# A change to a kernel

A Trainium2 kernel in raw Bass. Each change is traced through the code before it is run; then its result is given, and at the end why.

## The inputs

From the reference program:

~~~python
kernel_name = 'mk_xattn_ffn_d1_seqx_r4_5a5a89'
~~~

The reference program's inputs, by name, type and shape:

~~~text
x: float32 [4, 512, 256]
ctx_1024: float32 [4, 512, 256]
L0_xattn_Wq: float32 [256, 256]
L0_xattn_bq: float32 [256]
L0_xattn_Wk: float32 [256, 256]
L0_xattn_bk: float32 [256]
L0_xattn_Wv: float32 [256, 256]
L0_xattn_bv: float32 [256]
L0_xattn_Wo: float32 [256, 256]
L0_xattn_bo: float32 [256]
L0_ffn_w1: float32 [1024, 256]
L0_ffn_b1: float32 [1024]
L0_ffn_w2: float32 [256, 1024]
L0_ffn_b2: float32 [256]
~~~

## The kernel

This version passes the check below. Parts that the changes do not touch are left out, as marked.

~~~python
from contextlib import ExitStack
import concourse.bass as bass
from concourse import mybir
ALU = mybir.AluOpType
ACT = mybir.ActivationFunctionType
AX = mybir.AxisListType
F32 = mybir.dt.float32
F32R = mybir.dt.float32r
BF16 = mybir.dt.bfloat16
P = 128
B, S, D = 4, 512, 256
H, DH = 16, 16
F = 1024
REACH = 64
EPS = 1e-5
BIG = 3.0e38
C = D // P
TT = S // P
FC = F // P
QB = 32
NB = S // QB
WB = 2 * REACH // QB + 1
WIN = WB * QB
UNITS = 4
HU = H // UNITS
PER_BANK = 3
NWIN = UNITS * NB
STEPS = -(-NWIN // PER_BANK)
AHEAD = 3
RING = 6
TPAD = REACH // QB
TJ = NB + 2 * TPAD
SCALE = DH ** -0.5
C_IDENT, C_QUAD, C_HEAD, C_DELTA, C_EDGE = 0, 128, 256, 264, 296
C_END = C_EDGE + 2 * QB
def windows_of(t):
    return [(n // NB, n % NB, n - PER_BANK * t)
            for n in range(PER_BANK * t, min(PER_BANK * (t + 1), NWIN))]
def runs_of(t):
    out = []
    for u, j, slot in windows_of(t):
        if out and out[-1][0] == u:
            out[-1][2] += 1
        else:
            out.append([u, j, 1, slot])
    return out
def finished_blocks(t):
    out = []
    for u, j, n, _ in runs_of(t):
        before = max(0, j - TPAD)
        after = NB if j + n == NB else max(0, j + n - TPAD)
        if after > before:
            out.append((u, before, after))
    return out
def last_step(u):
    return (NB * (u + 1) - 1) // PER_BANK
class Banks:
    def __init__(self, names):
        self.place, self.uses = {}, [0] * 8
        for name, i in names:
            self.place[name] = (i, self.uses[i])
            self.uses[i] += 1
T1_AT = (12, 15)
FILL_AT = {STEPS: ("k", 0), STEPS + 1: ("q", 0), STEPS + 2: ("q", 1)}
HALF = S // 2
def bank_uses(prefetch, attention=True, weights=False):
    next_scores = [(("scores of next", t), t) for t in range(AHEAD)]
    if not attention:
        return Banks([(("k", 0), 3), (("norm1_t", 0), 5), (("norm1_t", 1), 0), (("k", 1), 4),
                      (("q", 0), 1), (("v", 0), 5)] + next_scores + [(("q", 1), 3), (("v", 1), 4)])
    names = []
    for t in range(STEPS + AHEAD + 1):
        if AHEAD <= t < STEPS:
            names.append((("scores", t), t % RING))
        for u in range(UNITS):
            if t - AHEAD - 1 == (NB * u) // PER_BANK:
                names.append((("context", u), 6 + u % 2))
        if prefetch and t in T1_AT:
            names.append((("norm1_t", T1_AT.index(t)), (t + 2) % RING))
        if prefetch and t in FILL_AT:
            names.append((FILL_AT[t], t % RING))
    names += [(("k", 1), 1), (("v", 0), 2)] * prefetch + [("alpha1", 3)] * weights
    names += [(("attn_out", i), (4, 5, 3, 0)[i]) for i in range(TT)]
    names += [(("v", 1), 1)] * prefetch + [("alpha2", 5)] * weights
    names += next_scores * prefetch
    names += [(("norm2_t", 0), 3), (("norm2_t", 1), 4)]
    names += [(("hidden", i), (5, 3, 4)[i % 3]) for i in range(FC)]
    return Banks(names + [(("ffn_out", i), 6 + i) for i in range(2)])
DVE_OWN = 60
def xattn_ffn_kernel(nc, x, ctx_t, wq_t, wk_t, wv_t, wo_t, w1_t, w2_t, cols, rows, consts, out):
    START, FIRST = bank_uses(True, attention=False), bank_uses(True, weights=True)
    LOOP, LAST = bank_uses(True), bank_uses(False)
    with ExitStack() as ctx:
        def sb(name, shape, dt=F32):
            return ctx.enter_context(nc.sbuf_tensor(name, shape, dt))
        def sem(name):
            return ctx.enter_context(nc.semaphore(name))
        bank = [ctx.enter_context(nc.psum_tensor(f"bank{i}", [P, 512], F32)) for i in range(8)]
# ... lines 99 to 106 left out
        x1_b2 = raw[:, 3 * S:5 * S].rearrange("p (t d) -> p t d", t=TT)
# ... lines 108 to 113 left out
        alpha2 = sb("alpha2", [P, D])
# ... lines 115 to 121 left out
        ones = sb("ones", [P, P])
# ... lines 123 to 125 left out
        ident = const[:, C_IDENT:C_IDENT + P]
# ... lines 127 to 135 left out
        norm1 = sb("norm1", [P, TT, D])
        norm1_t = sb("norm1_t", [P, C, S])
# ... lines 138 to 153 left out
        norm2 = sb("norm2", [P, TT, D])
        n2_hi = sb("n2_hi", [P, C, S], F32R)
        n2_lo = sb("n2_lo", [P, C, S], F32R)
# ... lines 157 to 166 left out
        y_free = sem("y_free")
# ... lines 168 to 171 left out
        filled = [sem(f"filled{i}") for i in range(8)]
        emptied = [sem(f"emptied{i}") for i in range(8)]
# ... lines 174 to 183 left out
        x1_b2_ready = sem("x1_b2_ready")
        stats2_ready, rstd2_ready, norm2_ready = sem("stats2_ready"), sem("rstd2_ready"), sem("norm2_ready")
        n2_hi_ready = sem("n2_hi_ready")
        hid_hi_ready, hid_lo_ready = sem("hid_hi_ready"), sem("hid_lo_ready")
        y_ready = sem("y_ready")
        def part(tile_ap, offset, *dims):
            return bass.AP(tile_ap.tensor, tile_ap.offset + offset, [tile_ap.ap[0], *dims])
        def uses_before(plan, b, name):
            if name[0] == "scores" and name[1] < AHEAD:
                name = ("scores of next", name[1])
                if plan is FIRST:
                    plan = START
                else:
                    plan, b, name = of_last_row(plan, b, name)
            i, n = plan.place[name]
            if plan is START:
                return i, n
            if plan is FIRST:
                return i, START.uses[i] + n
            return i, (b - 1) * LOOP.uses[i] + (START.uses[i] + FIRST.uses[i] + n)
        def of_last_row(plan, b, name):
            i, _ = LOOP.place[name]
            assert FIRST.place[name] == LOOP.place[name] and FIRST.uses[i] == LOOP.uses[i]
            return LOOP, b - 1, name
        def wait_filled(eng, plan, b, name):
            i, before = uses_before(plan, b, name)
            eng.wait_ge(filled[i], before + 1)
            return i
        def wait_read(eng, plan, b, name):
            i, before = uses_before(plan, b, name)
            eng.wait_ge(emptied[i], before + 1)
        class Own:
            def __init__(self, eng, done):
                self.eng, self.done, self.base, self.n = eng, done, 0, 0
            def mark(self, ins):
                self.n += 1
                return ins.then_inc(self.done, 1)
            def wait(self):
                self.eng.wait_ge(self.done, self.base + self.n)
            def enter(self, base):
                self.base, self.n = base, 0
        def tokens(dram, offset):
            return bass.AP(dram.tensor, offset, [[D, P], [P * D, TT], [1, D]])
        def features(dram, offset):
            return bass.AP(dram.tensor, offset, [[S, P], [P * S, C], [1, S]])
        block = ctx.enter_context(nc.Block())
        @block.sync
        def _(sp):
            def load_weights(tile, dram, loaded):
                sp.dma_start(tile, dram.rearrange("(c p) n -> p c n", p=P)).then_inc(loaded, 16)
            sp.dma_start(x_in[:, :, :], tokens(x, 0)).then_inc(x_loaded, 16)
            sp.dma_start(ctx_in[:, :, :], features(ctx_t, 0)).then_inc(ctx_loaded, 16)
            load_weights(wq[:, :, :], wq_t, wq_loaded)
            load_weights(wv[:, :, :], wv_t, wv_loaded)
            sp.dma_start(bo_row[:, :], rows[0:1, :].partition_broadcast(P)).then_inc(rows_loaded, 16)
            sp.dma_start(b2_row[:, :], rows[1:2, :].partition_broadcast(P)).then_inc(rows_loaded, 16)
            load_weights(w1, w1_t, w12_loaded)
            load_weights(w2, w2_t, w12_loaded)
            load_weights(wo[:, :, :], wo_t, wo_loaded)
            def load_row(next_row, rows_done, projected):
                sp.wait_ge(x_bo_ready, rows_done)
                sp.wait_ge(norm1_ready, rows_done)
                sp.dma_start(x_in[:, :, :], tokens(x, next_row)).then_inc(x_loaded, 16)
                sp.wait_ge(v_ready, projected)
                sp.dma_start(ctx_in[:, :, :], features(ctx_t, next_row)).then_inc(ctx_loaded, 16)
            load_row(S * D, 1, C)
            with sp.Fori(1, B - 1) as b:
                next_row = sp.snap(b * (S * D) + S * D)
                rows_done, projected = sp.snap(b + 1), sp.snap(C * b + C)
                load_row(next_row, rows_done, projected)
        @block.gpsimd
        def _(pool):
            own = Own(pool, pool_done)
            def rstd(stats_ready, made, ready, mv, dst, tiles):
                pool.wait_ge(stats_ready, made)
                own.mark(pool.tensor_tensor(dst[:, tiles], mv[:, tiles, 1], eps[:, tiles], ALU.add))
                own.wait()
                pool.tensor_tensor(dst[:, tiles], dst[:, tiles], minus_half[:, tiles],
                                   ALU.pow).then_inc(ready, 1)
            def add_row(dst, src, row, ready):
                pool.tensor_tensor(dst, src, part(row[:, :], 0, [0, TT], [1, D]), ALU.add).then_inc(ready, 1)
            def k_diag_odd(plan, b, m):
                wait_read(pool, plan, b, ("k", m))
                for p in range(HU):
                    dst = k_diag[:, 2 * m + 1, :, QB * p:QB * (p + 1)]
                    keys = k_t[:, m, :].rearrange("r (j k) -> r j k", k=QB)
                    mask = head_mask[:, 2 * p + 1:2 * p + 2]
                    if p == 0:
                        i = pool.tensor_tensor(dst, keys, part(mask, 0, [0, NB], [0, QB]), ALU.mult)
                    else:
                        i = pool.tensor_scalar(dst, keys, mask, 1.0, ALU.mult, ALU.mult)
                i.then_inc(k_diag_pool, 1)
            def add_bv(b, m, half):
                pool.wait_ge(ctx_raw_ready, 2 * C * b + (2 * m + half + 1))
                q = slice(HALF * half, HALF * (half + 1))
                pool.tensor_tensor(attn_t[:, m, q], num[:, m, q], part(bv[:, m:m + 1], 0, [0, HALF]),
                                   ALU.add).then_inc(attn_ready, 1)
            def iteration(plan, b):
                prefetch = plan is not LAST
                if prefetch:
                    rstd(stats1_ready, b + 2, rstd1_ready, mv1, rstd1, slice(0, TT))
                for m in range(C):
                    for half in range(2):
                        add_bv(b, m, half)
                for half in range(2):
                    rstd(stats2_ready, 2 * b + (half + 1), rstd2_ready, mv2, rstd2,
                         slice(TT // 2 * half, TT // 2 * (half + 1)))
                if prefetch:
                    k_diag_odd(plan, b, 0)
                wait_read(pool, plan, b, ("attn_out", TT - 1))
                if plan is FIRST:
                    wait_filled(pool, plan, b, "alpha2")
                add_row(x1_b2, x1[:, :, :], b2_row, x1_b2_ready)
                if prefetch:
                    k_diag_odd(plan, b, 1)
                    add_row(x_bo[:, :, :], x_in[:, :, :], bo_row, x_bo_ready)
            pool.memset(minus_half[:, :], -0.5)
            pool.memset(eps[:, :], EPS)
            pool.memset(ones[:, :], 1.0).then_inc(ones_ready, 1)
            pool.memset(v_ones[:, 0:UNITS // 2, :, :], 0.0).then_inc(zeros_ready, 1)
            pool.wait_ge(ones_ready, 1)
# ... lines 305 to 320 left out
        def _(act):
            def copy_norm1_t(plan, b, c):
                i = wait_filled(act, plan, b, ("norm1_t", c))
                act.activation(norm1_t[:, c, :], bank[i][:, :], ACT.Identity).then_inc(emptied[i], 1)
            def upper_norm1(plan, b, c):
                i = wait_filled(act, plan, b, ("norm1_t", c))
                act.activation(norm1_hi[:, c, :], bank[i][:, :], ACT.Identity).then_inc(norm1_hi_ready, 1)
            def upper_ctx(plan, b, c):
                if c == 0:
                    act.wait_ge(ctx_loaded, 16 * b + 32)
                    if plan is not FIRST:
                        for i in range(2):
                            wait_filled(act, *of_last_row(plan, b, ("ffn_out", i)))
                act.activation(ctx_hi[:, c, :], ctx_in[:, c, :], ACT.Identity).then_inc(ctx_hi_ready, 1)
            def project_bias(plan, b, kind, m):
                dst, bias = {"q": (q_dst, bq), "k": (k_dst, bk)}[kind]
                i = wait_filled(act, plan, b, (kind, m))
                act.activation(dst[m], bank[i][:, :], ACT.Identity, bias=bias[:, m:m + 1]).then_inc(emptied[i], 1)
            q_dst = [q_t[:, m, REACH:REACH + S] for m in range(C)]
            k_dst = [k_t[:, m, :] for m in range(C)]
            def exp_step(plan, b, t):
                act.wait_ge(shifted, b * STEPS + (t + 1))
                i, _ = uses_before(plan, b, ("scores", t))
                w = WIN * len(windows_of(t))
                act.activation(probs[:, t % 3, :, :].rearrange("p a b -> p (a b)")[:, 0:w],
                               bank[i][:, 0:w], ACT.Exp, scale=SCALE).then_inc(emptied[i], 1)
            def num_den(plan, b, u, half):
                m, r = u // 2, 64 * (u % 2)
                q = slice(HALF * half, HALF * (half + 1))
                i = wait_filled(act, plan, b, ("context", u))
                if u == 2:
                    act.wait_ge(ctx_raw_ready, 2 * C * b + (half + 1))
                act.activation(num[r:r + 64, m, q], bank[i][r:r + 64, q], ACT.Identity)
                act.activation(den[r:r + 64, q], bank[i][64 - r:128 - r, q],
                               ACT.Identity).then_inc(emptied[i] if half else half_read, 1)
            def sign_or_size(n, size):
                if n == 0:
                    act.wait_ge(w12_loaded, 32)
                w = raw[:, C * F // 2 * n:C * F // 2 * (n + 1)]
                sign = (sign1, sign2)[n // 2][:, :, :].rearrange("p a b -> p (a b)")
                if size:
                    act.wait_ge(signs_ready, n + 1)
                    act.activation(w, w, ACT.Abs).then_inc(abs_ready, 1)
                else:
                    act.activation(sign[:, C * F // 2 * (n % 2):C * F // 2 * (n % 2 + 1)], w,
                                   ACT.Sign).then_inc(signs_ready, 1)
            def iteration(plan, b):
                prefetch = plan is not LAST
                for t in range(STEPS + 2):
                    if prefetch and t + AHEAD in T1_AT:
                        upper_norm1(plan, b, T1_AT.index(t + AHEAD))
                    if t < STEPS:
                        exp_step(plan, b, t)
                    if prefetch and t + AHEAD in FILL_AT:
                        project_bias(plan, b, *FILL_AT[t + AHEAD])
                    for u in range(UNITS):
                        if t == last_step(u) + 2:
                            num_den(plan, b, u, 0)
                            num_den(plan, b, u, 1)
                    if plan is FIRST and t in (3, 4, 5):
                        i = t - 3
                        act.activation(w_hi[:, i, :, :], (wq, wk, wv)[i][:, :, :],
                                       ACT.Identity).then_inc(w_hi_ready, 1)
                    if prefetch and t in (9, 10):
                        upper_ctx(plan, b, t - 9)
                    if plan is FIRST and 8 <= t < 16:
                        sign_or_size((t - 8) // 2, t % 2 == 1)
                    if plan is not FIRST and t == 6:
                        act.wait_ge(y_ready, b)
                        act.dma_start(tokens(out, (b - 1) * (S * D)), y[:, :, :]).then_inc(y_free, 16)
                if prefetch:
                    project_bias(plan, b, "k", 1)
                act.activation(wait_slot[:, 1:2], ones[:, 0:1], ACT.Gelu)
                for c in range(C):
                    i = wait_filled(act, plan, b, ("norm2_t", c))
                    act.activation(n2_hi[:, c, :], bank[i][:, :], ACT.Identity).then_inc(n2_hi_ready, 1)
                if plan is FIRST:
                    wait_read(act, plan, b, "alpha1")
                for i in range(FC):
                    k = wait_filled(act, plan, b, ("hidden", i))
                    act.activation(hid[:, i % 3, :], bank[k][:, :], ACT.Gelu, bias=b1[:, i:i + 1],
                                   scale=alpha1[:, i:i + 1]).then_inc(emptied[k], 1)
                    wait_read(act, plan, b, ("hidden", i))
                    act.activation(hid_hi[:, i % 3, :], hid[:, i % 3, :],
                                   ACT.Identity).then_inc(hid_hi_ready, 1)
            act.dma_start(wk[:, :, :], wk_t.rearrange("(c p) n -> p c n", p=P)).then_inc(wk_loaded, 16)
            act.dma_start(const[:, :], consts).then_inc(const_loaded, 16)
            act.dma_start(col[:, :], cols).then_inc(const_loaded, 16)
            act.wait_ge(ones_ready, 1)
            act.activation(wait_slot[:, 1:2], ones[:, 0:1], ACT.Exp)
            act.wait_ge(const_loaded, 32)
            project_bias(START, 0, "k", 0)
            for c in range(C):
                copy_norm1_t(START, 0, c)
            project_bias(START, 0, "k", 1)
            act.wait_ge(tables_ready, 1)
            for m in range(C):
                project_bias(START, 0, "q", m)
            act.sem_inc(y_free, 16)
            iteration(FIRST, 0)
            with act.Fori(1, B - 1) as b:
                iteration(LOOP, b)
            iteration(LAST, B - 1)
            act.wait_ge(y_ready, B)
            act.dma_start(tokens(out, (B - 1) * S * D), y[:, :, :]).then_inc(y_free, 16)
            act.wait_ge(y_free, 16 * B + 16)
        @block.vector
        def _(dve):
            own = Own(dve, dve_done)
            def statistics(src, stats, mv, stats_ready, tiles):
                for t in tiles:
                    own.mark(dve.bn_stats(stats[:, t, :], src[:, t, :]))
                own.wait()
                dve.memset(wait_slot[:, 0:1], 0.0)
                for t in tiles:
                    i = dve.bn_aggr(mv[:, t, :], stats[:, t, :])
                i.then_inc(stats_ready, 1)
            def normalize(src, mv, rstd, dst, rstd_ready, made, ready, tiles):
                dve.wait_ge(rstd_ready, made)
                for t in tiles:
                    i = dve.tensor_scalar(dst[:, t, :], src[:, t, :], mv[:, t, 0:1], rstd[:, t:t + 1],
                                          ALU.subtract, ALU.mult)
                i.then_inc(ready, 1)
            def k_diag_even(plan, b, m, heads):
                wait_read(dve, plan, b, ("k", m))
                for p in heads:
                    i = dve.tensor_scalar(
                        k_diag[:, 2 * m, :, QB * p:QB * (p + 1)],
                        k_t[:, m, :].rearrange("r (j k) -> r j k", k=QB),
                        head_mask[:, 2 * p:2 * p + 1], None, ALU.mult)
                if HU - 1 in heads:
                    i.then_inc(k_diag_dve, 1)
            def v_transpose(plan, b, m):
                i = wait_filled(dve, plan, b, ("v", m))
                dve.transpose(v_t[:, m, :], bank[i][:, :]).then_inc(emptied[i], 1)
            def v_ones_set(m):
                dve.wait_ge(zeros_ready, m + 1)
                for u in (2 * m, 2 * m + 1):
                    dve.tensor_copy(part(v_ones[:, u, 0, 64 * (1 - u % 2):], 0, [P, NB], [DH, HU], [1, DH]),
                                    part(const[:, C_QUAD:], 0, [0, NB], [QB, HU], [0, DH]))
            def v_place(plan, b, m, heads):
                wait_read(dve, plan, b, ("v", m))
                for p in heads:
                    r = slice(QB * p, QB * (p + 1))
                    dst = v_ones[r, 2 * m, 0, DH * p:DH * (p + 1)]
                    i = dve.tensor_copy(
                        part(dst, 0, [NB * P + 64, 2], [P, NB], [1, DH]),
                        v_t[r, m, :].rearrange("k (j s d) -> k s j d", j=NB, s=2))
                if HU - 1 in heads:
                    i.then_inc(v_ready, 1)
            def step_max(plan, b, t, rows_on=0):
                i = wait_filled(dve, plan, b, (("scores", "scores of next")[rows_on], t))
                for u, j, n, slot in runs_of(t):
                    own.mark(dve.tensor_reduce(
# ... lines 475 to 492 left out
            def reciprocal(q):
                own.mark(dve.reciprocal(den[:, q], den[:, q]))
            def divide(m, half):
                own.wait()
                q = slice(HALF * half, HALF * (half + 1))
                dve.tensor_tensor(num[:, m, q], num[:, m, q], den[:, q], ALU.mult).then_inc(ctx_raw_ready, 1)
            def wait_num_den(plan, b, m, half):
                if half:
                    wait_read(dve, plan, b, ("context", 2 * m))
                    wait_read(dve, plan, b, ("context", 2 * m + 1))
                else:
                    dve.wait_ge(half_read, UNITS * b + (2 * m + 2))
            def mean_size(plan, name, dst, count):
                i = wait_filled(dve, plan, 0, name)
                dve.tensor_scalar(dst[:, :], bank[i][:, 0:dst.shape[1]], 1.0 / count, None,
                                  ALU.mult).then_inc(emptied[i], 1)
            def residual(plan, b, i):
                k = wait_filled(dve, plan, b, ("attn_out", i))
                dve.tensor_tensor(x1[:, i, :], bank[k][:, 0:D], x_bo[:, i, :], ALU.add).then_inc(emptied[k], 1)
            def statistics2(plan, b, half):
                tiles = range(TT // 2 * half, TT // 2 * (half + 1))
                for i in tiles:
                    wait_read(dve, plan, b, ("attn_out", i))
                statistics(x1, stats2, mv2, stats2_ready, tiles)
            def scale_out(plan, b, i):
                k = wait_filled(dve, *of_last_row(plan, b, ("ffn_out", i)))
                dve.tensor_tensor(norm2[:, 2 * i:2 * i + 2, :], bank[k][:, :].rearrange("p (t d) -> p t d", d=D),
                                  part(alpha2[:, :], 0, [0, 2], [1, D]), ALU.mult).then_inc(emptied[k], 1)
            def finish_row(plan, b):
                for i in range(2):
                    wait_read(dve, *of_last_row(plan, b, ("ffn_out", i)))
                dve.wait_ge(x1_b2_ready, b)
                dve.wait_ge(y_free, 16 * b)
                dve.tensor_tensor(y[:, :, :], norm2[:, :, :], x1_b2[:, :, :], ALU.add).then_inc(y_ready, 1)
            def iteration(plan, b):
                prefetch = plan is not LAST
                recip_at = (last_step(1) + AHEAD + 3, last_step(1) + AHEAD + 5)
                if plan is not FIRST:
                    for i in range(2):
                        scale_out(plan, b, i)
                for t in range(AHEAD, STEPS):
                    step_max(plan, b, t)
                    if plan is not FIRST and t == 4:
                        finish_row(plan, b)
                    if prefetch and t == (8 if plan is FIRST else 5):
                        dve.wait_ge(x_loaded, 16 * b + 32)
                        statistics(x_in, stats1, mv1, stats1_ready, range(TT))
                    if prefetch and t == (10 if plan is FIRST else 7):
                        normalize(x_in, mv1, rstd1, norm1, rstd1_ready, b + 2, norm1_ready, range(TT))
                    if prefetch and t - 1 in T1_AT:
                        c = T1_AT.index(t - 1)
                        i, _ = uses_before(plan, b, ("norm1_t", c))
                        dve.wait_ge(norm1_hi_ready, C * b + (c + 1))
                        dve.tensor_tensor(norm1_lo[:, c, :], bank[i][:, :], norm1_hi[:, c, :].bitcast(F32),
                                          ALU.subtract).then_inc(emptied[i], 1)
                    if prefetch and t in (14, 15):
                        c = t - 14
                        dve.wait_ge(ctx_hi_ready, C * b + (c + 1))
                        dve.tensor_tensor(ctx_lo[:, c, :], ctx_in[:, c, :], ctx_hi[:, c, :].bitcast(F32),
                                          ALU.subtract).then_inc(ctx_lo_ready, 1)
                    if plan is FIRST and t in (18, 19, 20):
                        i = t - 18
                        dve.wait_ge(w_hi_ready, i + 1)
                        dve.tensor_tensor(w_lo[:, i, :, :], (wq, wk, wv)[i][:, :, :],
                                          w_hi[:, i, :, :].bitcast(F32), ALU.subtract).then_inc(w_lo_ready, 1)
                    if plan is FIRST and t in (4, 5):
                        k_diag_even(START, 0, 1, range(2 * t - 8, 2 * t - 6))
# ... lines 560 to 563 left out
                    for half in range(2):
                        for piece in range(2):
                            if t == recip_at[half] + piece:
                                if piece == 0:
                                    wait_num_den(plan, b, 0, half)
                                q0 = HALF * half + HALF // 2 * piece
                                reciprocal(slice(q0, q0 + HALF // 2))
                                if piece == 1:
                                    divide(0, half)
                if prefetch:
                    k_diag_even(plan, b, 0, range(HU))
                for half in range(2):
                    wait_num_den(plan, b, 1, half)
                    reciprocal(slice(HALF * half, HALF * (half + 1)))
                    divide(1, half)
                dve.wait_ge(x_bo_ready, b + 1)
                halves = (range(TT // 2), range(TT // 2, TT))
                if plan is FIRST:
                    mean_size(plan, "alpha1", alpha1, D)
                for i in halves[0]:
                    residual(plan, b, i)
                statistics2(plan, b, 0)
                for i in halves[1]:
                    residual(plan, b, i)
                normalize(x1, mv2, rstd2, norm2, rstd2_ready, 2 * b + 1, norm2_ready, halves[0])
                statistics2(plan, b, 1)
                if prefetch:
                    v_transpose(plan, b, 0)
                    v_transpose(plan, b, 1)
                normalize(x1, mv2, rstd2, norm2, rstd2_ready, 2 * b + 2, norm2_ready, halves[1])
                if plan is FIRST:
                    mean_size(plan, "alpha2", alpha2, F)
                for c in range(C):
                    i, _ = uses_before(plan, b, ("norm2_t", c))
                    dve.wait_ge(n2_hi_ready, C * b + (c + 1))
                    dve.tensor_tensor(n2_lo[:, c, :], bank[i][:, :], n2_hi[:, c, :].bitcast(F32),
                                      ALU.subtract).then_inc(emptied[i], 1)
                for i in range(FC):
                    if prefetch:
                        heads = range(0, 2) if i in (3, 6) else range(2, HU)
                        if i < AHEAD:
                            step_max(plan, b, i, 1)
                        elif i < 5:
                            v_place(plan, b, 0, heads)
                        elif i == 5:
                            k_diag_even(plan, b, 1, range(HU))
                        else:
                            v_place(plan, b, 1, heads)
                    dve.wait_ge(hid_hi_ready, b * FC + (i + 1))
                    dve.tensor_tensor(hid_lo[:, i % 3, :], hid[:, i % 3, :], hid_hi[:, i % 3, :].bitcast(F32),
                                      ALU.subtract).then_inc(hid_lo_ready, 1)
            dve.memset(part_max[:, :, :, :], -BIG)
            dve.memset(max_diag[:, :, :].bitcast(F32), 0.0)
# ... lines 617 to 623 left out
            dve.tensor_copy(edge16[:, :, :].rearrange("p a b -> p (a b)"),
                            const[:, C_EDGE:C_END]).then_inc(tables_ready, 1)
            normalize(x_in, mv1, rstd1, norm1, rstd1_ready, 1, norm1_ready, range(TT))
            k_diag_even(START, 0, 0, range(HU))
            v_ones_set(0)
            v_transpose(START, 0, 0)
            step_max(START, -1, 0, 1)
            step_max(START, -1, 1, 1)
            step_max(START, -1, 2, 1)
            v_place(START, 0, 0, range(HU))
            v_transpose(START, 0, 1)
            iteration(FIRST, 0)
            before = own.n
            with dve.Fori(1, B - 1) as b:
                own.enter((b - 1) * DVE_OWN + before)
                iteration(LOOP, b)
                assert own.n == DVE_OWN, own.n
            own.enter((B - 2) * DVE_OWN + before)
            iteration(LAST, B - 1)
            for i in range(2):
                scale_out(LAST, B, i)
            finish_row(LAST, B)
        @block.tensor
        def _(pe):
            def take(plan, b, name):
                i, before = uses_before(plan, b, name)
                if not (isinstance(before, int) and before == 0):
                    pe.wait_ge(emptied[i], before)
                return i
            def keep_busy(n):
                for _ in range(n):
                    pe.matmul(bank[1][:, 0:P], ones[:, :], ones[:, :], start=True, stop=True)
            def transpose_norm(plan, b, kind, src, c, tiles=range(TT)):
                i, _ = uses_before(plan, b, (kind, c))
                if 0 in tiles:
                    take(plan, b, (kind, c))
                for t in tiles:
                    ins = pe.transpose(bank[i][:, P * t:P * (t + 1)], src[:, t, P * c:P * (c + 1)], ident)
                if TT - 1 in tiles:
                    ins.then_inc(filled[i], 1)
            def project(plan, b, kind, m):
                i = take(plan, b, (kind, m))
                half = slice(P * m, P * (m + 1))
                if plan is START:
                    w, src = {"q": (wq, norm1_t), "k": (wk, ctx_in), "v": (wv, ctx_in)}[kind]
                    passes = [(w[:, c, half], src[:, c, :]) for c in range(C)]
                else:
                    n = ("q", "k", "v").index(kind)
                    hi, lo = (norm1_hi, norm1_lo) if kind == "q" else (ctx_hi, ctx_lo)
                    passes = [(w[:, n, c, half], src[:, c, :]) for c in range(C)
                              for w, src in ((w_hi, hi), (w_lo, hi), (w_hi, lo))]
                for k, (w, src) in enumerate(passes):
                    ins = pe.matmul(bank[i][:, :], w, src, start=(k == 0), stop=(k == len(passes) - 1))
                ins.then_inc(filled[i], 1)
            def scores(plan, b, t, rows_on=0):
                i = take(plan, b, (("scores", "scores of next")[rows_on], t))
                b = b + rows_on
                n = len(windows_of(t))
                pe.matmul(part(bank[i][:, 0:1], 0, [WIN, n], [WIN - QB, 2], [1, QB]), ident16[:, :],
                          part(edge16[:, 0, 0:1], 0, [0, n], [QB, 2], [1, QB]),
                          start=True, stop=False, skip_group_check=True)
                for u, j, slot in windows_of(t):
                    if j == 0 and u % 2 == 0:
                        pe.wait_ge(k_diag_dve, C * b + (u // 2 + 1))
                    if j == 0 and u % 2 == 1:
                        pe.wait_ge(k_diag_pool, C * b + (u // 2 + 1))
                    w0 = 1 if j < TPAD else 0
                    w1_ = WB - 1 if j >= NB - TPAD else WB
                    ins = pe.matmul(bank[i][:, WIN * slot + QB * w0:WIN * slot + QB * w1_],
                                    k_diag[:, u, j, :], q_t[:, u // 2, QB * (j + w0):QB * (j + w1_)],
                                    start=False, stop=False, skip_group_check=True)
                ins.then_inc(filled[i], 1)
            def shift(plan, b, t):
                i, _ = uses_before(plan, b, ("scores", t))
                u, j, _ = windows_of(t)[-1]
                last = NB * u + min(j + 2 * TPAD, NB - 1)
                pe.wait_ge(max_ready, b * STEPS + (last // PER_BANK + 1))
                for u, j, n, slot in runs_of(t):
                    ins = pe.matmul(bank[i][:, WIN * slot:WIN * (slot + n)], quad_ones[:, :],
                                    part(max_diag[:, u % 2, QB * j:QB * j + 1], 0, [QB, n], [1, WIN]),
                                    start=False, stop=True, skip_group_check=True)
                ins.then_inc(shifted, 1)
            def context(plan, b, t):
                wait_read(pe, plan, b, ("scores", t))
                for u, j, slot in windows_of(t):
                    if j == 0:
# ... lines 710 to 717 left out
                    if j == NB - 1:
                        ins.then_inc(filled[i], 1)
            def attention_out(plan, b, i):
                pe.wait_ge(attn_ready, 2 * C * b + (2 * C - 1 + i // (TT // 2)))
                k = take(plan, b, ("attn_out", i))
                for m in range(C):
                    ins = pe.matmul(bank[k][:, 0:D], attn_t[:, m, P * i:P * (i + 1)], wo[:, m, :],
                                    start=(m == 0), stop=(m == C - 1))
                ins.then_inc(filled[k], 1)
            def sums_of_sizes(plan, which):
                k = take(plan, 0, which)
                pe.wait_ge(abs_ready, 2 if which == "alpha1" else 4)
                for i in range(FC):
                    if which == "alpha1":
                        for c in range(C):
                            ins = pe.matmul(bank[k][:, i:i + 1], w1[:, c, P * i:P * (i + 1)], ones[:, 0:1],
                                            start=(c == 0), stop=(c == C - 1))
                    else:
                        ins = pe.matmul(bank[k][:, 0:D], ones[:, :], w2[:, i, :],
                                        start=(i == 0), stop=(i == FC - 1))
                ins.then_inc(filled[k], 1)
            def hidden(plan, b, i):
                k = take(plan, b, ("hidden", i))
                for half in (n2_hi, n2_lo):
                    for c in range(C):
                        if i == 0 and half is n2_hi:
                            pe.wait_ge(n2_hi_ready, C * b + (c + 1))
                        if i == 0 and half is n2_lo:
                            wait_read(pe, plan, b, ("norm2_t", c))
                        ins = pe.matmul(bank[k][:, :], sign1[:, c, P * i:P * (i + 1)], half[:, c, :],
                                        start=(c == 0 and half is n2_hi),
                                        stop=(c == C - 1 and half is n2_lo))
                ins.then_inc(filled[k], 1)
            def ffn_out(plan, b, i):
                for half in (hid_hi, hid_lo):
                    pe.wait_ge(hid_hi_ready if half is hid_hi else hid_lo_ready, b * FC + (i + 1))
                    for t in range(TT):
                        k, _ = uses_before(plan, b, ("ffn_out", t // 2))
                        if i == 0 and t % 2 == 0 and half is hid_hi:
                            take(plan, b, ("ffn_out", t // 2))
                        ins = pe.matmul(bank[k][:, D * (t % 2):D * (t % 2 + 1)],
                                        half[:, i % 3, P * t:P * (t + 1)], sign2[:, i, :],
                                        start=(i == 0 and t % 2 == 0 and half is hid_hi),
                                        stop=(i == FC - 1 and half is hid_lo), skip_group_check=True)
                        if i == FC - 1 and t % 2 and half is hid_lo:
                            ins.then_inc(filled[k], 1)
            def iteration(plan, b):
                prefetch = plan is not LAST
                for t in range(AHEAD, STEPS + AHEAD + 1):
                    if AHEAD <= t < STEPS:
                        scores(plan, b, t)
                    if prefetch and t in T1_AT:
                        if t == T1_AT[0]:
                            pe.wait_ge(norm1_ready, b + 2)
                        transpose_norm(plan, b, "norm1_t", norm1, T1_AT.index(t))
                    if prefetch and t in FILL_AT:
                        if t == STEPS:
                            for c in range(C):
                                wait_read(pe, plan, b, ("norm1_t", c))
                            pe.wait_ge(ctx_lo_ready, C * b + C)
                            if plan is FIRST:
                                pe.wait_ge(w_lo_ready, 3)
                        project(plan, b, *FILL_AT[t])
                    if t > AHEAD:
                        context(plan, b, t - AHEAD - 1)
                    if AHEAD <= t < STEPS + AHEAD:
                        shift(plan, b, t - AHEAD)
                if plan is FIRST:
                    pe.wait_ge(wo_loaded, 16)
                if prefetch:
                    project(plan, b, "k", 1)
                    project(plan, b, "v", 0)
                if plan is FIRST:
                    sums_of_sizes(plan, "alpha1")
                if plan is LAST:
                    keep_busy(14)
                for i in range(TT):
                    attention_out(plan, b, i)
                if plan is LAST:
                    keep_busy(8)
                if prefetch:
                    project(plan, b, "v", 1)
                if plan is FIRST:
                    sums_of_sizes(plan, "alpha2")
                if prefetch:
                    scores(plan, b, 0, 1)
                for half in range(2):
                    if half and prefetch:
                        for t in range(1, AHEAD):
                            scores(plan, b, t, 1)
                    if half and plan is LAST:
                        keep_busy(8)
                    pe.wait_ge(norm2_ready, 2 * b + (half + 1))
                    for c in range(C):
                        transpose_norm(plan, b, "norm2_t", norm2, c,
                                       range(TT // 2 * half, TT // 2 * (half + 1)))
                for i in range(FC + 2):
                    if i < FC:
                        hidden(plan, b, i)
                    if i >= 2:
                        ffn_out(plan, b, i - 2)
            pe.wait_ge(ones_ready, 1)
            keep_busy(12)
            pe.wait_ge(ctx_loaded, 16)
            pe.wait_ge(wk_loaded, 16)
            project(START, 0, "k", 0)
            pe.wait_ge(const_loaded, 32)
            pe.wait_ge(norm1_ready, 1)
            for c in range(C):
                transpose_norm(START, 0, "norm1_t", norm1, c)
            project(START, 0, "k", 1)
            for c in range(C):
                wait_read(pe, START, 0, ("norm1_t", c))
            pe.wait_ge(wq_loaded, 16)
            project(START, 0, "q", 0)
            pe.wait_ge(wv_loaded, 16)
            project(START, 0, "v", 0)
            wait_read(pe, START, 0, ("q", 0))
            pe.wait_ge(tables_ready, 1)
            for t in range(AHEAD):
                scores(START, -1, t, 1)
            project(START, 0, "q", 1)
            project(START, 0, "v", 1)
            wait_read(pe, START, 0, ("q", 1))
            iteration(FIRST, 0)
            with pe.Fori(1, B - 1) as b:
                iteration(LOOP, b)
            iteration(LAST, B - 1)
def kernel(x, ctx_1024, L0_xattn_Wq, L0_xattn_bq, L0_xattn_Wk, L0_xattn_bk, L0_xattn_Wv, L0_xattn_bv,
           L0_xattn_Wo, L0_xattn_bo, L0_ffn_w1, L0_ffn_b1, L0_ffn_w2, L0_ffn_b2):
# ... lines 848 to 850 left out
    def t(a):
        return np.ascontiguousarray(np.asarray(a).T)
    def by_unit(a):
        a = np.asarray(a)
        shape = a.shape
        return np.ascontiguousarray(a.reshape(C, HU, 2, DH, -1).transpose(0, 2, 1, 3, 4).reshape(shape))
    def columns(a):
        return np.asarray(a).reshape(-1, P).T
# ... lines 859 to 876 left out
    args = [nc.dram_tensor(name, a.shape, mybir.dt.from_np(a.dtype), kind="ExternalInput").ap()
            for name, a in arrays.items()]
    out = nc.dram_tensor("y_out", (B, S, D), F32, kind="ExternalOutput").ap()
# ... lines 880 to 883 left out
~~~

## The check

Each version is built for the chip and then run in the instruction-level simulator with its race detector on. The run must end, and the outputs must be finite and agree with the reference within bounds. A version can fail by a data race, a semaphore race, a deadlock, NaN or inf, wrong values, a read of memory that it has not written, or a refusal by the build. The simulator fills memory that was never written with NaN and refuses most reads of bytes that still belong to an earlier tile.

## Change 1, to the kernel above

~~~diff
--- before.py
+++ after.py
@@ -80,10 +80,11 @@
         if prefetch and t in FILL_AT:
             names.append((FILL_AT[t], t % RING))
     names += [(("k", 1), 1), (("v", 0), 2)] * prefetch + [("alpha1", 3)] * weights
-    names += [(("attn_out", i), (4, 5, 3, 0)[i]) for i in range(TT)]
-    names += [(("v", 1), 1)] * prefetch + [("alpha2", 5)] * weights
-    names += next_scores * prefetch
-    names += [(("norm2_t", 0), 3), (("norm2_t", 1), 4)]
+    names += next_scores[:1] * prefetch
+    names += [(("attn_out", i), (4, 5, 3, 1)[i]) for i in range(TT)]
+    names += [(("v", 1), 2)] * prefetch + [("alpha2", 5)] * weights
+    names += next_scores[1:] * prefetch
+    names += [(("norm2_t", n), (3, 4)[n % C]) for n in range(2 * C)]
     names += [(("hidden", i), (5, 3, 4)[i % 3]) for i in range(FC)]
     return Banks(names + [(("ffn_out", i), 6 + i) for i in range(2)])
 DVE_OWN = 60
@@ -391,9 +392,10 @@
                 if prefetch:
                     project_bias(plan, b, "k", 1)
                 act.activation(wait_slot[:, 1:2], ones[:, 0:1], ACT.Gelu)
-                for c in range(C):
-                    i = wait_filled(act, plan, b, ("norm2_t", c))
-                    act.activation(n2_hi[:, c, :], bank[i][:, :], ACT.Identity).then_inc(n2_hi_ready, 1)
+                for n in range(2 * C):
+                    c, q = n % C, slice(HALF * (n // C), HALF * (n // C + 1))
+                    i = wait_filled(act, plan, b, ("norm2_t", n))
+                    act.activation(n2_hi[:, c, q], bank[i][:, 0:HALF], ACT.Identity).then_inc(n2_hi_ready, 1)
                 if plan is FIRST:
                     wait_read(act, plan, b, "alpha1")
                 for i in range(FC):
@@ -421,9 +423,11 @@
             with act.Fori(1, B - 1) as b:
                 iteration(LOOP, b)
             iteration(LAST, B - 1)
-            act.wait_ge(y_ready, B)
-            act.dma_start(tokens(out, (B - 1) * S * D), y[:, :, :]).then_inc(y_free, 16)
-            act.wait_ge(y_free, 16 * B + 16)
+            for i in range(2):
+                act.wait_ge(y_ready, B + i)
+                act.dma_start(tokens(out, (B - 1) * S * D)[:, 2 * i:2 * i + 2, :],
+                              y[:, 2 * i:2 * i + 2, :]).then_inc(y_free, 16)
+            act.wait_ge(y_free, 16 * B + 32)
         @block.vector
         def _(dve):
             own = Own(dve, dve_done)
@@ -514,6 +518,14 @@
                 for i in tiles:
                     wait_read(dve, plan, b, ("attn_out", i))
                 statistics(x1, stats2, mv2, stats2_ready, tiles)
+            def lower_norm2(plan, b, half):
+                q = slice(HALF * half, HALF * (half + 1))
+                for c in range(C):
+                    n = C * half + c
+                    i, _ = uses_before(plan, b, ("norm2_t", n))
+                    dve.wait_ge(n2_hi_ready, 2 * C * b + (n + 1))
+                    dve.tensor_tensor(n2_lo[:, c, q], bank[i][:, 0:HALF], n2_hi[:, c, q].bitcast(F32),
+                                      ALU.subtract).then_inc(emptied[i], 1)
             def scale_out(plan, b, i):
                 k = wait_filled(dve, *of_last_row(plan, b, ("ffn_out", i)))
                 dve.tensor_tensor(norm2[:, 2 * i:2 * i + 2, :], bank[k][:, :].rearrange("p (t d) -> p t d", d=D),
@@ -524,6 +536,13 @@
                 dve.wait_ge(x1_b2_ready, b)
                 dve.wait_ge(y_free, 16 * b)
                 dve.tensor_tensor(y[:, :, :], norm2[:, :, :], x1_b2[:, :, :], ALU.add).then_inc(y_ready, 1)
+            def finish_last_row(i):
+                t = slice(2 * i, 2 * i + 2)
+                scale_out(LAST, B, i)
+                wait_read(dve, *of_last_row(LAST, B, ("ffn_out", i)))
+                dve.wait_ge(x1_b2_ready, B)
+                dve.wait_ge(y_free, 16 * B)
+                dve.tensor_tensor(y[:, t, :], norm2[:, t, :], x1_b2[:, t, :], ALU.add).then_inc(y_ready, 1)
             def iteration(plan, b):
                 prefetch = plan is not LAST
                 recip_at = (last_step(1) + AHEAD + 3, last_step(1) + AHEAD + 5)
@@ -539,8 +558,8 @@
                         statistics(x_in, stats1, mv1, stats1_ready, range(TT))
                     if prefetch and t == (10 if plan is FIRST else 7):
                         normalize(x_in, mv1, rstd1, norm1, rstd1_ready, b + 2, norm1_ready, range(TT))
-                    if prefetch and t - 1 in T1_AT:
-                        c = T1_AT.index(t - 1)
+                    if prefetch and t in T1_AT:
+                        c = T1_AT.index(t)
                         i, _ = uses_before(plan, b, ("norm1_t", c))
                         dve.wait_ge(norm1_hi_ready, C * b + (c + 1))
                         dve.tensor_tensor(norm1_lo[:, c, :], bank[i][:, :], norm1_hi[:, c, :].bitcast(F32),
@@ -580,6 +599,8 @@
                 halves = (range(TT // 2), range(TT // 2, TT))
                 if plan is FIRST:
                     mean_size(plan, "alpha1", alpha1, D)
+                if prefetch:
+                    v_transpose(plan, b, 0)
                 for i in halves[0]:
                     residual(plan, b, i)
                 statistics2(plan, b, 0)
@@ -588,16 +609,12 @@
                 normalize(x1, mv2, rstd2, norm2, rstd2_ready, 2 * b + 1, norm2_ready, halves[0])
                 statistics2(plan, b, 1)
                 if prefetch:
-                    v_transpose(plan, b, 0)
                     v_transpose(plan, b, 1)
+                lower_norm2(plan, b, 0)
                 normalize(x1, mv2, rstd2, norm2, rstd2_ready, 2 * b + 2, norm2_ready, halves[1])
                 if plan is FIRST:
                     mean_size(plan, "alpha2", alpha2, F)
-                for c in range(C):
-                    i, _ = uses_before(plan, b, ("norm2_t", c))
-                    dve.wait_ge(n2_hi_ready, C * b + (c + 1))
-                    dve.tensor_tensor(n2_lo[:, c, :], bank[i][:, :], n2_hi[:, c, :].bitcast(F32),
-                                      ALU.subtract).then_inc(emptied[i], 1)
+                lower_norm2(plan, b, 1)
                 for i in range(FC):
                     if prefetch:
                         heads = range(0, 2) if i in (3, 6) else range(2, HU)
@@ -641,8 +658,7 @@
             own.enter((B - 2) * DVE_OWN + before)
             iteration(LAST, B - 1)
             for i in range(2):
-                scale_out(LAST, B, i)
-            finish_row(LAST, B)
+                finish_last_row(i)
         @block.tensor
         def _(pe):
             def take(plan, b, name):
@@ -652,15 +668,12 @@
                 return i
             def keep_busy(n):
                 for _ in range(n):
-                    pe.matmul(bank[1][:, 0:P], ones[:, :], ones[:, :], start=True, stop=True)
-            def transpose_norm(plan, b, kind, src, c, tiles=range(TT)):
-                i, _ = uses_before(plan, b, (kind, c))
-                if 0 in tiles:
-                    take(plan, b, (kind, c))
-                for t in tiles:
-                    ins = pe.transpose(bank[i][:, P * t:P * (t + 1)], src[:, t, P * c:P * (c + 1)], ident)
-                if TT - 1 in tiles:
-                    ins.then_inc(filled[i], 1)
+                    pe.matmul(bank[2][:, 0:P], ones[:, :], ones[:, :], start=True, stop=True)
+            def transpose_norm(plan, b, name, src, c, tiles):
+                i = take(plan, b, name)
+                for k, t in enumerate(tiles):
+                    ins = pe.transpose(bank[i][:, P * k:P * (k + 1)], src[:, t, P * c:P * (c + 1)], ident)
+                ins.then_inc(filled[i], 1)
             def project(plan, b, kind, m):
                 i = take(plan, b, (kind, m))
                 half = slice(P * m, P * (m + 1))
@@ -741,9 +754,9 @@
                 for half in (n2_hi, n2_lo):
                     for c in range(C):
                         if i == 0 and half is n2_hi:
-                            pe.wait_ge(n2_hi_ready, C * b + (c + 1))
+                            pe.wait_ge(n2_hi_ready, 2 * C * b + (C + c + 1))
                         if i == 0 and half is n2_lo:
-                            wait_read(pe, plan, b, ("norm2_t", c))
+                            wait_read(pe, plan, b, ("norm2_t", C + c))
                         ins = pe.matmul(bank[k][:, :], sign1[:, c, P * i:P * (i + 1)], half[:, c, :],
                                         start=(c == 0 and half is n2_hi),
                                         stop=(c == C - 1 and half is n2_lo))
@@ -769,7 +782,7 @@
                     if prefetch and t in T1_AT:
                         if t == T1_AT[0]:
                             pe.wait_ge(norm1_ready, b + 2)
-                        transpose_norm(plan, b, "norm1_t", norm1, T1_AT.index(t))
+                        transpose_norm(plan, b, ("norm1_t", T1_AT.index(t)), norm1, T1_AT.index(t), range(TT))
                     if prefetch and t in FILL_AT:
                         if t == STEPS:
                             for c in range(C):
@@ -789,6 +802,8 @@
                     project(plan, b, "v", 0)
                 if plan is FIRST:
                     sums_of_sizes(plan, "alpha1")
+                if prefetch:
+                    scores(plan, b, 0, 1)
                 if plan is LAST:
                     keep_busy(14)
                 for i in range(TT):
@@ -799,8 +814,6 @@
                     project(plan, b, "v", 1)
                 if plan is FIRST:
                     sums_of_sizes(plan, "alpha2")
-                if prefetch:
-                    scores(plan, b, 0, 1)
                 for half in range(2):
                     if half and prefetch:
                         for t in range(1, AHEAD):
@@ -809,7 +822,7 @@
                         keep_busy(8)
                     pe.wait_ge(norm2_ready, 2 * b + (half + 1))
                     for c in range(C):
-                        transpose_norm(plan, b, "norm2_t", norm2, c,
+                        transpose_norm(plan, b, ("norm2_t", C * half + c), norm2, c,
                                        range(TT // 2 * half, TT // 2 * (half + 1)))
                 for i in range(FC + 2):
                     if i < FC:
@@ -824,7 +837,7 @@
             pe.wait_ge(const_loaded, 32)
             pe.wait_ge(norm1_ready, 1)
             for c in range(C):
-                transpose_norm(START, 0, "norm1_t", norm1, c)
+                transpose_norm(START, 0, ("norm1_t", c), norm1, c, range(TT))
             project(START, 0, "k", 1)
             for c in range(C):
                 wait_read(pe, START, 0, ("norm1_t", c))
~~~

### Trace

1. Hunks, in order.
   - `bank_uses`: next-row scores 0 is listed before `attn_out`, `attn_out` 3 goes from bank 0 to 1, `v` 1 from bank 1 to 2, and `norm2_t` becomes four uses in banks 3, 4, 3, 4.
   - ACT: four half-width `n2_hi` copies; the final output DMA is split in two, with `y_ready` B, B+1 and `y_free` 16B+32.
   - DVE: new `lower_norm2` and `finish_last_row`; `norm1_lo` moves from t=13, 16 to t=12, 15; `v_transpose` 0 goes before the residuals; `lower_norm2(0)` goes between `v_transpose` 1 and the second `normalize`.
   - PE: `keep_busy` uses bank 2; `transpose_norm` takes a name and packs columns; `hidden` waits change; `scores(plan, b, 0, 1)` moves ahead of `attention_out`.

2. Bank tables for FIRST, to compare with PE issue order.
   - Bank 0: scores 6, 12, 18, q1, next 0.
   - Bank 1: 7, 13, 19, k1, attn_out 3, next 1.
   - Bank 2: 8, norm1_t 0, 14, 20, v0, v1, next 2.
   - Bank 3: 3, 9, 15, 21, alpha1, attn_out 2, norm2_t 0, norm2_t 2, hidden 1, 4, 7.
   - Bank 4: 4, 10, 16, k0, attn_out 0, norm2_t 1, norm2_t 3, hidden 2, 5.
   - Bank 5: 5, 11, norm1_t 1, 17, q0, attn_out 1, alpha2, hidden 0, 3, 6.

   PE issues k1, v0, alpha1, next 0, attn_out 0..3, v1, alpha2, norm2_t 0 and 1, next 1 and 2, norm2_t 2 and 3, hidden. Each bank's list order equals its issue order. The table puts next 1 and 2 before all of `norm2_t`, but they share no bank with it.

3. `of_last_row` asserts equal places and totals in FIRST and LOOP. Do the alphas break this? They sit in banks 3 and 5 only. The assert is reached for next scores (banks 0, 1, 2) and `ffn_out` (6, 7), where FIRST and LOOP are identical. It holds.

4. Does the earlier `scores(plan, b, 0, 1)` read ready operands? It needs `q_t[:, 0]`, written by ACT from q0 in bank 5, but `take` waits on bank 0, emptied by q1. ACT runs `project_bias` q0 at its t=20 and q1 at t=21, and ACT is a strict FIFO by the Trainium skill's PSUM page. The q1 increment therefore comes after q0. That an increment on the last of several instructions covers the earlier ones is also how `num_den` signals its `num` write. `k_diag[:, 0]` is covered by `k_diag_dve >= C*(b+1)+1`: in row 0 that is 3, reached after START m=0, START m=1 and FIRST m=0. Windows 0 to 2 all have u=0, so no pool wait appears.

5. Can that wait close a cycle? DVE issues `k_diag_even(plan, b, 0, ...)` after its t loop. It needs only ACT's k0 read, which PE fed at t=22. Nothing DVE waits for before it depends on attention output. PE passes.

6. Moved `v_transpose(plan, b, 0)`: it waits for v0, which PE issues ahead of alpha1 and attn_out. The earlier `v_t[:, 0]` reader is DVE's own `v_place` in the preceding row. v1 in bank 2 takes after v0 is emptied, and DVE empties v0 before any residual. Next 2 takes after v1 is emptied. Closed.

7. `norm1_lo` at t=12: does DVE wait on something that needs its own later step? It waits for ACT's `upper_norm1` before exp 9. That needs PE's transpose at t=12, which takes bank 2 once exp 8 is done. `shift(8)` at PE t=11 has last = 16+14 = 30, so max step 10, already made. `norm1_ready` came at DVE t=10 or 7. At t=15: the ACT copy precedes exp 12, the PE transpose needs exp 11, and `shift(11)` has last 39, so step 13; DVE has finished 15. ACT must also have passed `upper_ctx` at its t=9 and 10. The old DVE code already waited for `ctx_hi` at t=14 and 15: c=0 at t=14 before any such wait at 16, and now c=1 of `norm1` follows the t=14 wait but precedes the t=15 wait. Both ACT copies need the same `ctx_loaded` value, so nothing new is required. Part of `iteration` is left out there; no guess is needed.

8. `norm2_t` halves. n=0 goes to bank 3 (after residual 2) and n=1 to bank 4 (after residual 0). Each transposes tiles 0 and 1 into columns 0 to 255; n=2 and 3 put tiles 2 and 3 there as well. ACT writes `n2_hi[:, c, q]` with q = 0:256 or 256:512, which matches. `lower_norm2` reads `bank[i][:, 0:HALF]`, written in full. PE n=2 takes bank 3 after `lower_norm2(0)`, c=0.

   The cycle question: PE half 1 needs next 1 (attn_out 3 emptied by residual 3), next 2 (`v_transpose` 1) and `norm2_ready` 2b+2. DVE reaches that after `lower_norm2(0)`, which waits for ACT n=0, 1, which waits for PE half 0, which waits for the first `normalize` only. v1 and alpha2 on PE precede half 0 and need v0, attn_out 1 and `abs_ready`. No cycle.

9. Counts: `n2_hi_ready` gains 4 per row, and DVE waits 4b+n+1. `hidden` waits 4b+3 and 4b+4; n=2 implies n=0 by ACT order, so both halves of c=0 are written. For `n2_lo`, `wait_read` of n=2 and 3 follows both DVE passes. ACT and DVE never read one bank together, since DVE waits for the ACT copy. The last old readers of `n2_hi` and `n2_lo` were PE instructions ahead of the transpose that gates the new writes, and PE had waited for DVE's earlier reads of `n2_hi`.

10. `keep_busy` in bank 2: at the start it is unused. In LAST its last use is scores 20, whose exp read PE awaited in `context`; v0, v1 and next 2 are absent. Bank 1 now holds attn_out 3, so leaving it there would have overwritten data; the move avoids that.

11. attn_out 3 in bank 1: pool's `wait_read` follows the name through the table. `DVE_OWN`: the moved operations carry no `own.mark`; `bn_stats`, reciprocals and maxima are unchanged, so 60 stands.

12. Tail. `y_ready` reaches 3 from rows 0 to 2, then 4 and 5, matching B and B+1. `y_free` is 16 + 3·16 = 64 = 16B before, then 96 = 16B+32, a wait for the full total of both DMAs. The second DVE wait for 64 can overlap the first half's DMA increments, but 64 was already met on that engine before that DMA was issued. y halves are disjoint bytes. `scale_out` and the add are separated by `wait_read`. `norm2` is overwritten after all transposes, since `ffn_out` is filled.

13. All `transpose_norm` callers printed use the new signature, and operands keep their engines and dtypes.

14. No fault was found. The riskiest new access is PE's norm2_t 2 write into bank 3 after DVE's half read, closed by `take` on `emptied[3]`. A clean run is forecast, with unprinted buffer aliases the remaining doubt.

Verdict before the run: it passes the check (chance of passing: 87 in 100).

### Result

The version passed the check.

## Why change 1 passed

A near version failed with a data race:

~~~text
PsumBankConflict: PSUM bank conflict (core 0): DVE READ(bank1) and the earlier PE WRITE(bank1) both use PSUM bank 1, partitions 0-31, and nothing orders them: the earlier instruction is PE instruction #1250 and engine DVE is only synchronized with PE instructions through #1242.
Prior Instruction I-3270 :  PE Matmult out=[dt.float32@bank1_set:[[512, 128], [1, 128]]] in=[dt.float32@ones_set:[[128, 128], [1, 128]], dt.float32@ones_set:[[128, 128], [1, 128]]] start_tensor_calc=True stop_tensor_calc=True tile_size=(128, 128) tile_position=(0, 0) 
[cut]
~~~

From that version to this one (the hunks that bear on the fault; 11 others are left out):

~~~diff
--- before.py
+++ after.py
@@ -655,13 +669,10 @@
             def keep_busy(n):
                 for _ in range(n):
-                    pe.matmul(bank[1][:, 0:P], ones[:, :], ones[:, :], start=True, stop=True)
-            def transpose_norm(plan, b, kind, src, c, tiles=range(TT)):
-                i, _ = uses_before(plan, b, (kind, c))
-                if 0 in tiles:
-                    take(plan, b, (kind, c))
-                for t in tiles:
-                    ins = pe.transpose(bank[i][:, P * t:P * (t + 1)], src[:, t, P * c:P * (c + 1)], ident)
-                if TT - 1 in tiles:
-                    ins.then_inc(filled[i], 1)
+                    pe.matmul(bank[2][:, 0:P], ones[:, :], ones[:, :], start=True, stop=True)
+            def transpose_norm(plan, b, name, src, c, tiles):
+                i = take(plan, b, name)
+                for k, t in enumerate(tiles):
+                    ins = pe.transpose(bank[i][:, P * k:P * (k + 1)], src[:, t, P * c:P * (c + 1)], ident)
+                ins.then_inc(filled[i], 1)
             def project(plan, b, kind, m):
                 i = take(plan, b, (kind, m))
~~~

The place most easily broken is PSUM bank 1. The change puts `attn_out` 3 there, via `(4, 5, 3, 1)[i]`, while `keep_busy` formerly wrote `bank[1][:, 0:P]`. In the LAST row PE runs `keep_busy(8)` straight after `attention_out(plan, b, 3)`, with no wait, while DVE's `residual` reads that bank after `wait_filled`, which orders it only behind the attention matmuls.

The near version already had `attn_out` 3 in bank 1 (the `attn_out` line is not among the printed hunks, and the message shows DVE reading bank 1 behind the filler) but kept `bank[1]`. Its message names a PE matmul of `ones` into bank 1, instruction #1250, against a DVE read synchronized only through #1242. The gap is 8, the length of `keep_busy(8)`, so #1250 is likely its last matmul and the read likely residual 3. The row is not named.

The line that prevents it is `pe.matmul(bank[2][:, 0:P], ...)`. In LAST bank 2's last user is scores 20, whose exp read PE has awaited in `context`; v0, v1 and next 2 are absent there.

In the kernel before the change `attn_out` 3 sat in bank 0, so bank 1 was free for the filler. The deciding rule, that accesses by two engines to one bank and quadrant must be ordered, is in the message and in the Trainium skill's PSUM page.

On a chip. No chip run of this version is shown, and a pass in the simulator leaves that open.

The trace in hindsight. The forecast was right. Step 10 decided it: it saw that bank 1 "now holds attn_out 3" and that leaving the filler there would overwrite data.

Step 8 is false where it says PE half 0 "waits for the first `normalize` only": `take` also waits on `emptied[3]` and `emptied[4]`, raised by residuals 2 and 0. DVE runs both before that `normalize`, so its no-cycle finding stands.

Recounted and sound: shift maxima 30 and 39 (steps 10 and 13), `k_diag_dve` 3, `y_free` 64 then 96, `y_ready` 4 and 5. Steps 7 and 11 rest partly on left-out lines of `iteration` and `step_max`. The pass settles the doubt about unprinted buffer aliases for the simulator only.

To carry over. When a change moves a result to another PSUM bank, check filler matmuls that write a fixed bank outside the bank plan, at each call, against the reads still open in that bank.
